# A change to a kernel

A Trainium2 kernel in Tile for eight cores. Each change is traced through the code before it is run; then its result is given, and at the end why.

## The inputs

From the reference program:

~~~python
kernel_name = 'mk_perceiver_d1_seqx_r4_47a45c'
~~~

The reference program's inputs, by name, type and shape, before any split over the cores:

~~~text
x: bfloat16 [16, 64, 256]
ctx_1024: bfloat16 [16, 256, 256]
L0_xattn_Wq: bfloat16 [256, 256]
L0_xattn_bq: bfloat16 [256]
L0_xattn_Wk: bfloat16 [256, 256]
L0_xattn_bk: bfloat16 [256]
L0_xattn_Wv: bfloat16 [256, 256]
L0_xattn_bv: bfloat16 [256]
L0_xattn_Wo: bfloat16 [256, 256]
L0_xattn_bo: bfloat16 [256]
L0_attn_W_qkv: bfloat16 [768, 256]
L0_attn_b_qkv: bfloat16 [768]
L0_attn_W_lat: bfloat16 [16, 16]
L0_attn_b_lat: bfloat16 [16]
L0_attn_W_proj: bfloat16 [256, 256]
L0_attn_b_proj: bfloat16 [256]
L0_ffn_router_w: bfloat16 [256, 8]
L0_ffn_router_b: bfloat16 [8]
L0_ffn_expert_up: bfloat16 [8, 1024, 256]
L0_ffn_expert_down: bfloat16 [8, 256, 1024]
~~~

## The kernel

This version passes the check below.

~~~python
import numpy as np
import ml_dtypes
import concourse.bass as bass
import concourse.tile as tile
from concourse import mybir
BF = mybir.dt.bfloat16
F32 = mybir.dt.float32
ACT = mybir.ActivationFunctionType
ALU = mybir.AluOpType
AX = mybir.AxisListType
NK = 256.0
EPS = 1e-5
NP = 3
MS, MA = 36.57, 0.4286
def input_shard_spec():
    ax = ("core_a", "core_b", "hbm")
    return {"x": (ax, None, None), "ctx_1024": (ax, None, None)}
def _window_counts():
    s, w = 64, 7
    half = w // 2
    cnt = np.zeros((s, s), np.float64)
    for i in range(s):
        a, b = max(0, i - half), min(s, i + half + 1)
        for k in range(a, b):
            cnt[i, k] += 1
        pad = w - (b - a)
        if pad > 0:
            cnt[i, s - 1 if a == 0 else 0] += pad
    return cnt
def _consts():
    bf = ml_dtypes.bfloat16
    p = np.arange(128)
    parts = {}
    parts["ident"] = np.eye(128)
    e = np.zeros((128, 2, 128))
    for c in range(2):
        e[p % 32 == c, c, :] = -1.0
    parts["E"] = e.reshape(128, 256)
    e2 = np.zeros((128, 2, 2, 64))
    for b in range(2):
        for c in range(2):
            e2[p % 32 == 16 * b + 2 * c, b, c, :] = -1.0
    parts["E2"] = e2.reshape(128, 256)
    isel = np.zeros((128, 2, 2, 64))
    for s in range(2):
        for g in range(4):
            for j in range(32):
                isel[32 * g + j, s, :, 32 * s + j] = 1.0
    parts["isel"] = isel.reshape(128, 256)
    cnt = _window_counts()
    lm = np.where(cnt > 0, np.log(np.maximum(cnt, 1)), -30000.0)
    hi = lm.astype(bf).astype(np.float64)
    lo = np.where(cnt > 0, lm - hi, 0.0)
    lmv = np.zeros((128, 2, 2, 64))
    for s in range(2):
        for g in range(4):
            for j in range(32):
                lmv[32 * g + j, s, 0] = hi[32 * s + j]
                lmv[32 * g + j, s, 1] = lo[32 * s + j]
    parts["lm"] = lmv.reshape(128, 256)
    parts["bm"] = (p[:, None] // 16 == np.arange(8)[None, :]).astype(np.float64)
    off, cols, o = {}, [], 0
    for k, v in parts.items():
        off[k] = o
        o += v.shape[1]
        cols.append(v)
    off["ident"] = 0
    cb = np.concatenate(cols, 1).astype(np.float32).astype(bf)
    cf = np.zeros((128, 4), np.float32)
    cf[:, 0] = np.where((p // 16) % 2 == 0, 0.25, 0.0)
    cf[:, 1] = np.where((p // 16) % 2 == 1, 0.25, 0.0)
    return cb, off, cf
def kernel(tc, ins, outs):
    nc = tc.nc
    v, a, pe, gp = nc.vector, nc.scalar, nc.tensor, nc.gpsimd
    out = outs[0]
    cb_np, off, cf_np = _consts()
    cb_d = nc.inline_tensor(cb_np, name="cb_const")
    cf_d = nc.inline_tensor(cf_np, name="cf_const")
    with tc.sbuf_pool(name="w", bufs=1) as wp, tc.sbuf_pool(name="t", bufs=2) as tp, \
            tc.psum_pool(name="big", bufs=5) as bigp, tc.psum_pool(name="sm", bufs=2) as smp, \
            tc.psum_pool(name="res", bufs=1) as resp:
        def big(shape, dt=F32):
            return bigp.tile(shape, dt, tag="big", name="big")
        def sm(shape, dt=F32):
            return smp.tile(shape, dt, tag="sm", name="sm")
        x_sb = wp.tile([128, 256], BF, name="x_sb")
        nc.sync.dma_start(out=x_sb[:], in_=ins["x"].rearrange("b s d -> (b s) d"))
        ctxT = wp.tile([128, 2, 512], BF, name="ctxT")
        nc.sync.dma_start_transpose(out=ctxT[:], in_=ins["ctx_1024"].rearrange("b s d -> (b s) d"))
        def loadw(name, key, eng, n=2):
            t = wp.tile([128, n, 256], BF, name=name)
            eng.dma_start(out=t[:], in_=ins[key].rearrange("(c p) d -> p c d", p=128))
            return t
        cb = wp.tile([128, cb_np.shape[1]], BF, name="cb")
        cf = wp.tile([128, 4], F32, name="cf")
        bqr = wp.tile([1, 256], BF, name="bqr")
        nc.scalar.dma_start(out=cb[:, 0:128], in_=cb_d[:, 0:128])
        wq = loadw("wq", "L0_xattn_Wq", nc.scalar)
        wk = loadw("wk", "L0_xattn_Wk", nc.scalar)
        nc.scalar.dma_start(out=cf[:], in_=cf_d[:, :])
        nc.scalar.dma_start(out=bqr[:], in_=ins["L0_xattn_bq"][:].unsqueeze(0))
        nc.scalar.dma_start(out=cb[:, 128:], in_=cb_d[:, 128:])
        wv = loadw("wv", "L0_xattn_Wv", nc.scalar)
        wqkv = loadw("wqkv", "L0_attn_W_qkv", nc.scalar, 6)
        wo = wp.tile([128, 2, 256], BF, name="wo")
        for r in range(2):
            nc.scalar.dma_start(out=wo[:, r, :], in_=ins["L0_xattn_Wo"].rearrange("(x r d) n -> r x d n", r=2, d=16)[r])
        ones = wp.tile([128, 256], BF, name="ones")
        v.memset(ones[:], 1.0)
        mhalf = wp.tile([128, 1], F32, name="mhalf")
        v.memset(mhalf[:], -0.5)
        ecst = wp.tile([128, 8], F32, name="ecst")
        v.memset(ecst[:], float(np.e))
        warm = wp.tile([128, 1], F32, name="warm")
        gp.tensor_tensor(out=warm[:], in0=ecst[:, 0:1], in1=mhalf[:], op=ALU.pow)
        rows = wp.tile([128, 10, 256], BF, name="rows")
        v.memset(rows[:], 0.0)
        R = {k: i for i, k in enumerate(["bl", "bv", "bo", "aq", "ak", "av", "bp", "kl", "vl", "rb"])}
        gp.dma_start(out=rows[0:1, R["bv"], :], in_=ins["L0_xattn_bv"][:].unsqueeze(0))
        gp.dma_start(out=rows[0:1, R["aq"]:R["aq"] + 3, :], in_=ins["L0_attn_b_qkv"][:].rearrange("(a c d) -> a c d", a=1, c=3))
        gp.dma_start(out=rows[0:1, R["bl"], 0:128].rearrange("p (h d) -> p h d", d=16), in_=ins["L0_attn_b_lat"][:].unsqueeze(0).unsqueeze(0).to_broadcast([1, 8, 16]))
        wl = wp.tile([128, 16], BF, name="wl")
        gp.dma_start(out=wl[:], in_=ins["L0_attn_W_lat"][:, :].unsqueeze(0).to_broadcast([8, 16, 16]))
        for k, key in (("bo", "L0_xattn_bo"), ("bp", "L0_attn_b_proj")):
            gp.dma_start(out=rows[0:1, R[k], :], in_=ins[key][:].unsqueeze(0))
        gp.dma_start(out=rows[0:1, R["rb"], 0:8], in_=ins["L0_ffn_router_b"][:].unsqueeze(0))
        rw = wp.tile([128, 2, 8], BF, name="rw")
        gp.dma_start(out=rw[:], in_=ins["L0_ffn_router_w"].rearrange("(c p) e -> p c e", p=128))
        wprojT = wp.tile([128, 2, 256], BF, name="wprojT")
        nc.sync.dma_start_transpose(out=wprojT[:], in_=ins["L0_attn_W_proj"][:, :])
        upT, dnT = [], []
        for e in range(8):
            u = wp.tile([128, 2, 1024], BF, name=f"up{e}")
            nc.sync.dma_start_transpose(out=u[:], in_=ins["L0_ffn_expert_up"][e])
            d = wp.tile([128, 8, 256], BF, name=f"dn{e}")
            nc.sync.dma_start_transpose(out=d[:], in_=ins["L0_ffn_expert_down"][e])
            upT.append(u)
            dnT.append(d)
        ident = cb[:, off["ident"]:off["ident"] + 128]
        E = cb[:, off["E"]:off["E"] + 256].rearrange("p (c k) -> p c k", c=2)
        E2 = cb[:, off["E2"]:off["E2"] + 256].rearrange("p (b c k) -> p b c k", b=2, c=2)
        isel = cb[:, off["isel"]:off["isel"] + 256].rearrange("p (s q) -> p s q", s=2)
        lm = cb[:, off["lm"]:off["lm"] + 256].rearrange("p (s h k) -> p s h k", s=2, h=2)
        bm = cb[:, off["bm"]:off["bm"] + 8]
        def row(k):
            return rows[:, R[k], :]
        def layernorm(src, name):
            st = tp.tile([128, 6], F32, tag="st", name="st")
            v.bn_stats(out=st[:], in_=src)
            mv = tp.tile([128, 2], F32, tag="mv", name="mv")
            v.bn_aggr(out=mv[:], in_=st[:])
            ve = tp.tile([128, 1], F32, tag="ve", name="ve")
            v.tensor_scalar(out=ve[:], in0=mv[:, 1:2], scalar1=EPS, scalar2=None, op0=ALU.add)
            rs = tp.tile([128, 1], F32, tag="rs", name="rs")
            gp.tensor_tensor(out=rs[:], in0=ve[:], in1=mhalf[:], op=ALU.pow)
            xh = tp.tile([128, 256], BF, tag="xh", name="xh")
            v.tensor_scalar(out=xh[:], in0=src, scalar1=mv[:, 0:1], scalar2=rs[:], op0=ALU.subtract, op1=ALU.mult)
            ps = sm([128, 2, 128], BF)
            for c in range(2):
                pe.transpose(ps[:, c, :], xh[:, c * 128:(c + 1) * 128], ident)
            xT = wp.tile([128, 2, 128], BF, name=name)
            v.tensor_copy(out=xT[:], in_=ps[:])
            return xT
        res = resp.tile([128, 256], F32, name="res")
        pe.matmul(res[:], lhsT=ident, rhs=x_sb[:], start=True, stop=True)
        xT1 = layernorm(x_sb[:], "xT1")
        def q_project(xT, wt, bias, name):
            ps = sm([128, 2, 128])
            for c in range(2):
                for kc in range(2):
                    pe.matmul(ps[:, c, :], lhsT=wt(kc, c), rhs=xT[:, kc, :], start=kc == 0, stop=False)
                pe.matmul(ps[:, c, :], lhsT=bias[:, c * 128:(c + 1) * 128], rhs=ones[0:bias.shape[0], 0:128], start=False, stop=True)
            q = wp.tile([128, 2, 2, 2, 64], BF, name=name)
            src = ps[:].rearrange("p c (b q) -> p c b q", b=2)
            v.tensor_scalar(out=q[:, :, :, 0, :], in0=src, scalar1=cf[:, 0:1], scalar2=None, op0=ALU.mult)
            a.activation(q[:, :, :, 1, :], src, ACT.Copy, scale=cf[:, 1:2])
            return q
        q1 = q_project(xT1, lambda kc, c: wq[:, kc, c * 128:(c + 1) * 128], bqr[:], "q1")
        cs = tp.tile([128, 2, 2], F32, name="cs")
        v.tensor_reduce(out=cs[:], in_=ctxT[:].rearrange("p c (b k) -> p c b k", b=2), axis=AX.X, op=ALU.add)
        csb = tp.tile([128, 2, 2], BF, name="csb")
        v.tensor_scalar(out=csb[:], in0=cs[:], scalar1=-1.0 / NK, scalar2=None, op0=ALU.mult)
        mk_ps = sm([128, 2, 2])
        for c in range(2):
            for kc in range(2):
                pe.matmul(mk_ps[:, c, :], lhsT=wk[:, kc, c * 128:(c + 1) * 128], rhs=csb[:, kc, :], start=kc == 0, stop=kc == 1)
        mk = tp.tile([128, 2, 2], F32, name="mk")
        v.tensor_copy(out=mk[:], in_=mk_ps[:])
        kT = wp.tile([128, 2, 512], BF, name="kT")
        for c in range(2):
            ps = big([128, 512])
            for kc in range(2):
                pe.matmul(ps[:], lhsT=wk[:, kc, c * 128:(c + 1) * 128], rhs=ctxT[:, kc, :], start=kc == 0, stop=kc == 1)
            a.activation(kT[:, c, 0:256], ps[:, 0:256], ACT.Identity, bias=mk[:, c, 0:1])
            v.tensor_scalar(out=kT[:, c, 256:512], in0=ps[:, 256:512], scalar1=mk[:, c, 1:2], scalar2=None, op0=ALU.add)
        thl = [wp.tile([128, 4, 32], BF, name=f"thl{b}") for b in range(2)]
        low = [wp.tile([128, 4, 2], F32, name=f"low{b}") for b in range(2)]
        for b in range(2):
            gp.memset(thl[b][:], 0.0)
        def tau(b):
            return thl[b][:, :, 0:2]
        def small(tag):
            return tp.tile([128, 4, 2], F32, tag=tag, name=tag)
        def row_max(b):
            mx = small(f"mx{b}")
            for g in range(4):
                ps = big([128, 2, 256])
                sl = slice(32 * g, 32 * g + 32)
                for c in range(2):
                    pe.matmul(ps[:, c, :], lhsT=q1[sl, c, b, :, :], rhs=kT[sl, c, b * 256:(b + 1) * 256], start=True, stop=True,
                              tile_position=(32 * g, 0))
                v.tensor_reduce(out=mx[:, g, :], in_=ps[:], axis=AX.X, op=ALU.max)
            return mx
        def first_tau(b, mx):
            v.tensor_scalar(out=low[b][:], in0=mx[:], scalar1=-1.0, scalar2=-1.0 / NK, op0=ALU.add, op1=ALU.max)
            dn = small("dn")
            v.tensor_scalar(out=dn[:], in0=mx[:], scalar1=MS, scalar2=4.0, op0=ALU.mult, op1=ALU.add)
            nu = small("nu")
            v.scalar_tensor_tensor(out=nu[:], in0=mx[:], scalar=1.0 / MS, in1=mx[:], op0=ALU.subtract, op1=ALU.mult)
            v.reciprocal(out=dn[:], in_=dn[:])
            v.scalar_tensor_tensor(out=nu[:], in0=nu[:], scalar=MA * MS, in1=dn[:], op0=ALU.mult, op1=ALU.mult)
            v.tensor_tensor(out=tau(b), in0=nu[:], in1=low[b][:], op=ALU.max)
        tauT = [None, None]
        def spread_tau(b):
            ps = sm([128, 128], BF)
            pe.transpose(ps[:], thl[b][:].rearrange("p g r -> p (g r)"), ident)
            tauT[b] = tp.tile([128, 128], BF, tag=f"tauT{b}", name="tauT")
            v.tensor_copy(out=tauT[b][:], in_=ps[:])
        def scores(b):
            pss = [big([128, 2, 2, 128]) for g in range(4)]
            for c in range(2):
                for kc in range(2):
                    k0 = b * 256 + kc * 128
                    for g in range(4):
                        sl = slice(32 * g, 32 * g + 32)
                        pe.matmul(pss[g][:, c, kc, :], lhsT=kT[sl, c, k0:k0 + 128], rhs=q1[sl, c, b, :, :], start=True, stop=False, tile_position=(32 * g, 0))
                    for g in range(4):
                        sl = slice(32 * g, 32 * g + 32)
                        pe.matmul(pss[g][:, c, kc, :], lhsT=E[sl, c, :], rhs=tauT[b][sl, :], start=False, stop=True, tile_position=(32 * g, 0))
            return pss
        def support(b, g, ps, on_dve=False):
            pt = tp.tile([128, 2, 2, 128], BF, tag=f"pt{b}{g}", name="pt")
            if on_dve:
                v.tensor_scalar(out=pt[:], in0=ps[:], scalar1=0.0, scalar2=None, op0=ALU.max)
            else:
                a.activation(pt[:], ps[:], ACT.Relu)
            ct = tp.tile([128, 2, 2, 128], BF, tag=f"ct{b}{g}", name="ct")
            v.tensor_scalar(out=ct[:], in0=pt[:], scalar1=0.0, scalar2=None, op0=ALU.is_gt)
            return pt, ct
        def sums(g, fs, pts):
            for i in range(2):
                for c in range(2):
                    for kc in range(2):
                        pe.matmul(fs[:, i, g, c:c + 1], lhsT=pts[i][:, c, kc, :], rhs=ones[:, 0:1], start=kc == 0, stop=kc == 1)
        def next_tau(b, fs, p):
            w_ = small("w_")
            cn = small("cn")
            v.reciprocal(out=cn[:], in_=fs[:, 1])
            v.scalar_tensor_tensor(out=w_[:], in0=fs[:, 0], scalar=1.0, in1=cn[:], op0=ALU.subtract, op1=ALU.mult)
            if p < NP - 2:
                l_ = small("l_")
                v.tensor_scalar(out=l_[:], in0=tau(b), scalar1=1.0 / NK, scalar2=None, op0=ALU.add)
                v.scalar_tensor_tensor(out=l_[:], in0=fs[:, 0], scalar=1.0, in1=l_[:], op0=ALU.is_ge, op1=ALU.mult)
                v.scalar_tensor_tensor(out=low[b][:], in0=l_[:], scalar=-1.0 / NK, in1=low[b][:], op0=ALU.add, op1=ALU.max)
            v.scalar_tensor_tensor(out=w_[:], in0=w_[:], scalar=1.4 if p == 0 else 1.0, in1=tau(b), op0=ALU.mult, op1=ALU.add)
            v.tensor_tensor(out=tau(b), in0=w_[:], in1=low[b][:], op=ALU.max)
        for b in range(2):
            first_tau(b, row_max(b))
            spread_tau(b)
        v17 = wp.tile([128, 4, 16, 17], BF, name="v17")
        gp.memset(v17[:], 1.0)
        for b in range(2):
            ps = big([128, 2, 256])
            for t in range(2):
                for kc in range(2):
                    pe.matmul(ps[:, t, :], lhsT=ctxT[:, kc, (b * 2 + t) * 128:(b * 2 + t + 1) * 128], rhs=wv[:, kc, :], start=kc == 0, stop=False)
                pe.matmul(ps[:, t, :], lhsT=ones[:, 0:128], rhs=row("bv"), start=False, stop=True)
            for t in range(2):
                a.copy(out=v17[:, b * 2 + t, :, 0:16], in_=ps[:, t].rearrange("p (h d) -> p h d", d=16))
        wlx = tp.tile([128, 8, 16], BF, name="wlx")
        gp.tensor_tensor(out=wlx[:], in0=wl[:].unsqueeze(1).to_broadcast([128, 8, 16]), in1=bm.unsqueeze(2).to_broadcast([128, 8, 16]), op=ALU.mult)
        bd_ps = sm([128, 128], BF)
        pe.transpose(bd_ps[:], wlx[:].rearrange("p h j -> p (h j)"), ident)
        bd = wp.tile([128, 128], BF, name="bd")
        a.copy(out=bd[:], in_=bd_ps[:])
        wT = wp.tile([128, 2, 768], BF, name="wT")
        for kc in range(2):
            for j0, nj in ((0, 4), (4, 2)):
                ps = big([128, nj, 128])
                for j in range(nj):
                    pe.matmul(ps[:, j, :], lhsT=wqkv[:, j0 + j, kc * 128:(kc + 1) * 128], rhs=ident if j0 + j < 2 else bd[:], start=True, stop=True)
                a.copy(out=wT[:, kc, j0 * 128:(j0 + nj) * 128], in_=ps[:].rearrange("p j d -> p (j d)"))
        col_ps = sm([128, 4])
        for i in range(4):
            src = row("ak" if i < 2 else "av")
            pe.matmul(col_ps[:, i:i + 1], lhsT=src[:, (i % 2) * 128:(i % 2 + 1) * 128], rhs=ones[:, 0:1], start=True, stop=True)
        col = tp.tile([128, 4], BF, name="col")
        a.copy(out=col[:], in_=col_ps[:])
        brow_ps = sm([1, 4, 128])
        for i in range(4):
            pe.matmul(brow_ps[0:1, i, :], lhsT=col[:, i:i + 1], rhs=bd[:], start=True, stop=False)
            pe.matmul(brow_ps[0:1, i, :], lhsT=ones[:, 0:1], rhs=row("bl")[:, 0:128], start=False, stop=True)
        a.copy(out=rows[0:1, R["kl"]:R["kl"] + 2, :].rearrange("p a d -> p (a d)"), in_=brow_ps[:].rearrange("p i d -> p (i d)"))
        halves = [(p, b) for p in range(NP) for b in range(2)]
        pv = {}
        def values_of(b, g, pts):
            for i in range(2):
                for c in range(2):
                    for r in range(2):
                        for kc in range(2):
                            pe.matmul(pv[b][64 * r:64 * r + 64, i, c * 4 + g, :], lhsT=pts[i][:, c, kc, 64 * r:64 * r + 64],
                                      rhs=v17[:, b * 2 + kc, 8 * c + 2 * g + r, :], start=kc == 0, stop=kc == 1, tile_position=(0, 64 * r))
        oT = wp.tile([128, 2, 2, 64], BF, name="oT")
        def cross_out(b):
            o = pv[b]
            cn = tp.tile([128, 8], F32, tag="ocn", name="ocn")
            v.reciprocal(out=cn[:], in_=o[:, 1, :, 16])
            d_ = tp.tile([128, 8], F32, tag="od", name="od")
            v.scalar_tensor_tensor(out=d_[:], in0=o[:, 0, :, 16], scalar=1.0, in1=cn[:], op0=ALU.subtract, op1=ALU.mult)
            t_ = tp.tile([128, 8, 16], F32, tag="ot", name="ot")
            v.tensor_tensor(out=t_[:], in0=o[:, 1, :, 0:16], in1=d_[:].unsqueeze(2).to_broadcast([128, 8, 16]), op=ALU.mult)
            o1 = tp.tile([128, 128], BF, tag="o1", name="o1")
            v.tensor_tensor(out=o1[:].rearrange("p (x d) -> p x d", d=16), in0=o[:, 0, :, 0:16], in1=t_[:], op=ALU.subtract)
            ps = sm([128, 128], BF)
            pe.transpose(ps[:], o1[:], ident)
            a.copy(out=oT[:, :, b, :], in_=ps[:].rearrange("p (r q) -> p r q", r=2))
        pss = {}
        with tc.manual_schedule(engines={mybir.EngineType.PE, mybir.EngineType.Activation, mybir.EngineType.DVE}):
            pss[0, 0] = scores(0)
            for i, (p, b) in enumerate(halves):
                last = p == NP - 1
                acc_ = pv.setdefault(b, None) if last else None
                if last:
                    pv[b] = sm([128, 2, 8, 17])
                else:
                    fs = sm([128, 2, 4, 2])
                for g in range(4):
                    pts = support(b, g, pss[p, b][g], on_dve=last and g == 3)
                    if g == 2 and i + 1 < len(halves):
                        n = halves[i + 1]
                        pss[n] = scores(n[1])
                    if last:
                        values_of(b, g, pts)
                    else:
                        sums(g, fs, pts)
                if last:
                    cross_out(b)
                else:
                    next_tau(b, fs, p)
                    spread_tau(b)
        pe.matmul(res[:], lhsT=ones[:, 0:128], rhs=row("bo"), start=False, stop=False, skip_group_check=True)
        for r in range(2):
            pe.matmul(res[:], lhsT=oT[:, r].rearrange("p b q -> p (b q)"), rhs=wo[:, r, :], start=False, stop=r == 1, skip_group_check=True)
        xT2 = layernorm(res[:], "xT2")
        q2 = q_project(xT2, lambda kc, c: wT[:, kc, c * 128:(c + 1) * 128], row("aq"), "q2")
        kl_ps = sm([128, 2, 128])
        for c in range(2):
            for kc in range(2):
                pe.matmul(kl_ps[:, c, :], lhsT=wT[:, kc, 256 + c * 128:256 + (c + 1) * 128], rhs=xT2[:, kc, :], start=kc == 0, stop=False)
            pe.matmul(kl_ps[:, c, :], lhsT=row("kl")[:, c * 128:(c + 1) * 128], rhs=ones[:, 0:128], start=False, stop=True)
        klT = wp.tile([128, 2, 128], BF, name="klT")
        v.tensor_copy(out=klT[:], in_=kl_ps[:])
        vl_ps = sm([128, 256])
        for kc in range(2):
            pe.matmul(vl_ps[:], lhsT=xT2[:, kc, :], rhs=wT[:, kc, 512:768], start=kc == 0, stop=False)
        pe.matmul(vl_ps[:], lhsT=ones[:, 0:128], rhs=row("vl"), start=False, stop=True)
        vl = wp.tile([128, 16, 17], BF, name="vl")
        gp.memset(vl[:], 1.0)
        a.copy(out=vl[:, :, 0:16], in_=vl_ps[:].rearrange("p (h d) -> p h d", d=16))
        mx2 = tp.tile([128, 4, 2, 2], F32, name="mx2")
        for g in range(4):
            sl = slice(32 * g, 32 * g + 32)
            ps = big([128, 2, 2, 64])
            for s in range(2):
                for hl in range(2):
                    pe.matmul(ps[:].rearrange("p b c k -> p (b c) k"), lhsT=isel[sl, s, :], rhs=lm[sl, s, hl, :].unsqueeze(1).to_broadcast([32, 4, 64]),
                              start=s + hl == 0, stop=s + hl == 2, tile_position=(32 * g, 0))
            for b in range(2):
                for c in range(2):
                    pe.matmul(ps[:, b, c, :], lhsT=q2[sl, c, b, :, :], rhs=klT[sl, c, b * 64:(b + 1) * 64], start=False, stop=True, tile_position=(32 * g, 0), skip_group_check=True)
            v.tensor_reduce(out=mx2[:, g], in_=ps[:], axis=AX.X, op=ALU.max)
        ml = wp.tile([128, 4, 32], BF, name="ml")
        gp.memset(ml[:], 0.0)
        for b in range(2):
            v.tensor_copy(out=ml[:, :, 16 * b:16 * b + 4].rearrange("p g (c h) -> p g c h", h=2)[:, :, :, 0], in_=mx2[:, :, b, :])
        ml_ps = sm([128, 128], BF)
        pe.transpose(ml_ps[:], ml[:].rearrange("p g r -> p (g r)"), ident)
        mT = tp.tile([128, 128], BF, name="mT")
        v.tensor_copy(out=mT[:], in_=ml_ps[:])
        P2 = wp.tile([128, 4, 2, 128], BF, name="P2")
        for g in range(4):
            sl = slice(32 * g, 32 * g + 32)
            ps = big([128, 2, 128])
            for b in range(2):
                pp = slice(64 * b, 64 * b + 64)
                tpos = (32 * g, 64 * b)
                for s in range(2):
                    for hl in range(2):
                        pe.matmul(ps[pp, :, :], lhsT=lm[sl, s, hl, :], rhs=isel[sl, s, :].unsqueeze(1).to_broadcast([32, 2, 128]),
                                  start=s + hl == 0, stop=s + hl == 2, tile_position=tpos)
                for c in range(2):
                    pe.matmul(ps[pp, c, :], lhsT=klT[sl, c, b * 64:(b + 1) * 64], rhs=q2[sl, c, b, :, :], start=False, stop=False, tile_position=tpos, skip_group_check=True)
                    pe.matmul(ps[pp, c, :], lhsT=E2[sl, b, c, :], rhs=mT[sl, :], start=False, stop=True, tile_position=tpos, skip_group_check=True)
            a.activation(P2[:, g], ps[:], ACT.Exp)
        gl = tp.tile([128, 1], BF, name="gl")
        a.activation(gl[:], P2[:, 3, 1, 127:128], ACT.Gelu)
        o2_ps = sm([128, 16, 17])
        for b in range(2):
            pp = slice(64 * b, 64 * b + 64)
            for h in range(16):
                c, g, r = h // 8, (h % 8) // 2, h % 2
                pe.matmul(o2_ps[pp, h, :], lhsT=P2[pp, g, c, r * 64:(r + 1) * 64], rhs=vl[pp, h, :], start=True, stop=True, tile_position=(64 * b, 64 * b))
        rd = tp.tile([128, 16], F32, name="rd")
        v.reciprocal(out=rd[:], in_=o2_ps[:, :, 16])
        o2 = tp.tile([128, 16, 16], BF, name="o2")
        v.tensor_tensor(out=o2[:], in0=o2_ps[:, :, 0:16], in1=rd[:].unsqueeze(2).to_broadcast([128, 16, 16]), op=ALU.mult)
        o2T_ps = sm([128, 2, 128], BF)
        for c in range(2):
            pe.transpose(o2T_ps[:, c, :], o2[:].rearrange("p h d -> p (h d)")[:, c * 128:(c + 1) * 128], ident)
        o2T = wp.tile([128, 2, 128], BF, name="o2T")
        v.tensor_copy(out=o2T[:], in_=o2T_ps[:])
        pe.matmul(res[:], lhsT=ones[:, 0:128], rhs=row("bp"), start=False, stop=False, skip_group_check=True)
        for c in range(2):
            pe.matmul(res[:], lhsT=o2T[:, c, :], rhs=wprojT[:, c, :], start=False, stop=c == 1, skip_group_check=True)
        xT3 = layernorm(res[:], "xT3")
        acc = wp.tile([128, 256], F32, name="acc")
        a.copy(out=acc[:], in_=res[:])
        lg_ps = sm([128, 8])
        for c in range(2):
            pe.matmul(lg_ps[:], lhsT=xT3[:, c, :], rhs=rw[:, c, :], start=c == 0, stop=False)
        pe.matmul(lg_ps[:], lhsT=ones[:, 0:128], rhs=row("rb")[:, 0:8], start=False, stop=True)
        lg = tp.tile([128, 8], F32, name="lg")
        v.tensor_copy(out=lg[:], in_=lg_ps[:])
        m8 = tp.tile([128, 8], F32, name="m8")
        v.max(out=m8[:], in_=lg[:])
        df = tp.tile([128, 8], F32, name="df")
        v.tensor_scalar(out=df[:], in0=lg[:], scalar1=m8[:, 0:1], scalar2=None, op0=ALU.subtract)
        ex = tp.tile([128, 8], F32, name="ex")
        gp.tensor_tensor(out=ex[:], in0=ecst[:], in1=df[:], op=ALU.pow)
        se = tp.tile([128, 1], F32, name="se")
        v.tensor_reduce(out=se[:], in_=ex[:], axis=AX.X, op=ALU.add)
        v.reciprocal(out=se[:], in_=se[:])
        comb = wp.tile([128, 8], F32, name="comb")
        v.scalar_tensor_tensor(out=comb[:], in0=lg[:], scalar=m8[:, 1:2], in1=ex[:], op0=ALU.is_ge, op1=ALU.mult)
        v.tensor_scalar(out=comb[:], in0=comb[:], scalar1=se[:], scalar2=None, op0=ALU.mult)
        obf = wp.tile([128, 256], BF, name="obf")
        for e in range(8):
            hs = []
            for half in range(2):
                ps = big([128, 4, 128])
                for j in range(4):
                    f0 = (half * 4 + j) * 128
                    for c in range(2):
                        pe.matmul(ps[:, j, :], lhsT=upT[e][:, c, f0:f0 + 128], rhs=xT3[:, c, :], start=c == 0, stop=c == 1)
                h = tp.tile([128, 4, 128], BF, tag=f"h{half}", name="h")
                a.activation(h[:], ps[:], ACT.Gelu)
                hs.append(h)
            y = sm([128, 256])
            for j in range(8):
                pe.matmul(y[:], lhsT=hs[j // 4][:, j % 4, :], rhs=dnT[e][:, j, :], start=j == 0, stop=j == 7)
            v.scalar_tensor_tensor(out=obf[:] if e == 7 else acc[:], in0=y[:], scalar=comb[:, e:e + 1], in1=acc[:], op0=ALU.mult, op1=ALU.add)
        every = wp.tile([128, 8, 256], BF, name="every")
        with tc.collective(replica_groups=[list(range(8))], shared_outs=[every[:]], sems=1) as cc:
            (recv,) = cc.sems
            cc.remote_dma_broadcast_einops(every[:], obf[:], remote_sem=recv, repeat="R p f -> S p R f")
            cc.wait_inc(recv, 16, acquire=[every[:]])
        nc.sync.dma_start(out=out.rearrange("(r b) s d -> (b s) r d", r=8), in_=every[:])
~~~

## The check

Each version is built for the chip and then run in the instruction-level simulator with its race detector on. The run must end, and the outputs must be finite and agree with the reference within bounds. A version can fail by a data race, a semaphore race, a deadlock, NaN or inf, wrong values, a read of memory that it has not written, or a refusal by the build. The simulator fills memory that was never written with NaN and refuses most reads of bytes that still belong to an earlier tile. Tile gives a tile its slot at its first write; tiles of one tag take their slots in the order in which the code first writes them, while other ready work may be reordered; a deadlock over slots is found when the kernel is built.

## Change 1, to the kernel above

~~~diff
--- before.py
+++ after.py
@@ -41,23 +41,15 @@
         for c in range(2):
             e2[p % 32 == 16 * b + 2 * c, b, c, :] = -1.0
     parts["E2"] = e2.reshape(128, 256)
-    isel = np.zeros((128, 2, 2, 64))
-    for s in range(2):
-        for g in range(4):
-            for j in range(32):
-                isel[32 * g + j, s, :, 32 * s + j] = 1.0
-    parts["isel"] = isel.reshape(128, 256)
+    q = np.arange(64)
+    isel = np.zeros((2, 64, 2, 64))
+    isel[:, q, :, q] = 1.0
+    parts["isel"] = isel.reshape(128, 128)
     cnt = _window_counts()
     lm = np.where(cnt > 0, np.log(np.maximum(cnt, 1)), -30000.0)
     hi = lm.astype(bf).astype(np.float64)
     lo = np.where(cnt > 0, lm - hi, 0.0)
-    lmv = np.zeros((128, 2, 2, 64))
-    for s in range(2):
-        for g in range(4):
-            for j in range(32):
-                lmv[32 * g + j, s, 0] = hi[32 * s + j]
-                lmv[32 * g + j, s, 1] = lo[32 * s + j]
-    parts["lm"] = lmv.reshape(128, 256)
+    parts["lm"] = np.tile(np.concatenate([hi, lo], 0), (1, 2))
     parts["bm"] = (p[:, None] // 16 == np.arange(8)[None, :]).astype(np.float64)
     off, cols, o = {}, [], 0
     for k, v in parts.items():
@@ -113,6 +105,7 @@
         ecst = wp.tile([128, 8], F32, name="ecst")
         v.memset(ecst[:], float(np.e))
         warm = wp.tile([128, 1], F32, name="warm")
+        a.activation(warm[:], ones[:, 0:1], ACT.Relu)
         gp.tensor_tensor(out=warm[:], in0=ecst[:, 0:1], in1=mhalf[:], op=ALU.pow)
         rows = wp.tile([128, 10, 256], BF, name="rows")
         v.memset(rows[:], 0.0)
@@ -140,8 +133,8 @@
         ident = cb[:, off["ident"]:off["ident"] + 128]
         E = cb[:, off["E"]:off["E"] + 256].rearrange("p (c k) -> p c k", c=2)
         E2 = cb[:, off["E2"]:off["E2"] + 256].rearrange("p (b c k) -> p b c k", b=2, c=2)
-        isel = cb[:, off["isel"]:off["isel"] + 256].rearrange("p (s q) -> p s q", s=2)
-        lm = cb[:, off["lm"]:off["lm"] + 256].rearrange("p (s h k) -> p s h k", s=2, h=2)
+        isel = cb[:, off["isel"]:off["isel"] + 128]
+        lm = cb[:, off["lm"]:off["lm"] + 128]
         bm = cb[:, off["bm"]:off["bm"] + 8]
         def row(k):
             return rows[:, R[k], :]
@@ -178,9 +171,12 @@
             return q
         q1 = q_project(xT1, lambda kc, c: wq[:, kc, c * 128:(c + 1) * 128], bqr[:], "q1")
         cs = tp.tile([128, 2, 2], F32, name="cs")
-        v.tensor_reduce(out=cs[:], in_=ctxT[:].rearrange("p c (b k) -> p c b k", b=2), axis=AX.X, op=ALU.add)
+        junk = tp.tile([128, 256], BF, name="junk")
+        for b in range(2):
+            for c in range(2):
+                a.activation(junk[:], ctxT[:, c, b * 256:(b + 1) * 256], ACT.Copy, scale=-1.0 / NK, accum_out=cs[:, c, b:b + 1])
         csb = tp.tile([128, 2, 2], BF, name="csb")
-        v.tensor_scalar(out=csb[:], in0=cs[:], scalar1=-1.0 / NK, scalar2=None, op0=ALU.mult)
+        v.tensor_copy(out=csb[:], in_=cs[:])
         mk_ps = sm([128, 2, 2])
         for c in range(2):
             for kc in range(2):
@@ -239,35 +235,34 @@
                         sl = slice(32 * g, 32 * g + 32)
                         pe.matmul(pss[g][:, c, kc, :], lhsT=E[sl, c, :], rhs=tauT[b][sl, :], start=False, stop=True, tile_position=(32 * g, 0))
             return pss
-        def support(b, g, ps, on_dve=False):
+        def kept(b, g, ps, on_dve=False):
             pt = tp.tile([128, 2, 2, 128], BF, tag=f"pt{b}{g}", name="pt")
             if on_dve:
                 v.tensor_scalar(out=pt[:], in0=ps[:], scalar1=0.0, scalar2=None, op0=ALU.max)
             else:
                 a.activation(pt[:], ps[:], ACT.Relu)
+            return pt
+        def support(b, g, pt):
             ct = tp.tile([128, 2, 2, 128], BF, tag=f"ct{b}{g}", name="ct")
             v.tensor_scalar(out=ct[:], in0=pt[:], scalar1=0.0, scalar2=None, op0=ALU.is_gt)
-            return pt, ct
+            return ct
         def sums(g, fs, pts):
             for i in range(2):
                 for c in range(2):
                     for kc in range(2):
                         pe.matmul(fs[:, i, g, c:c + 1], lhsT=pts[i][:, c, kc, :], rhs=ones[:, 0:1], start=kc == 0, stop=kc == 1)
-        def next_tau(b, fs, p):
-            w_ = small("w_")
-            cn = small("cn")
-            v.reciprocal(out=cn[:], in_=fs[:, 1])
-            v.scalar_tensor_tensor(out=w_[:], in0=fs[:, 0], scalar=1.0, in1=cn[:], op0=ALU.subtract, op1=ALU.mult)
+        def newton(b, fs, p):
+            cn, w_, l_, lw = small("cn"), small("w_"), small("l_"), small("lw")
+            yield v.reciprocal(out=cn[:], in_=fs[:, 1])
+            yield v.scalar_tensor_tensor(out=w_[:], in0=fs[:, 0], scalar=1.0, in1=cn[:], op0=ALU.subtract, op1=ALU.mult)
+            yield v.scalar_tensor_tensor(out=w_[:], in0=w_[:], scalar=1.4 if p == 0 else 1.0, in1=tau(b), op0=ALU.mult, op1=ALU.add)
+            v.tensor_scalar(out=l_[:], in0=tau(b), scalar1=1.0 / NK, scalar2=None, op0=ALU.add)
+            yield v.tensor_tensor(out=tau(b), in0=w_[:], in1=low[b][:], op=ALU.max)
             if p < NP - 2:
-                l_ = small("l_")
-                v.tensor_scalar(out=l_[:], in0=tau(b), scalar1=1.0 / NK, scalar2=None, op0=ALU.add)
-                v.scalar_tensor_tensor(out=l_[:], in0=fs[:, 0], scalar=1.0, in1=l_[:], op0=ALU.is_ge, op1=ALU.mult)
-                v.scalar_tensor_tensor(out=low[b][:], in0=l_[:], scalar=-1.0 / NK, in1=low[b][:], op0=ALU.add, op1=ALU.max)
-            v.scalar_tensor_tensor(out=w_[:], in0=w_[:], scalar=1.4 if p == 0 else 1.0, in1=tau(b), op0=ALU.mult, op1=ALU.add)
-            v.tensor_tensor(out=tau(b), in0=w_[:], in1=low[b][:], op=ALU.max)
+                v.scalar_tensor_tensor(out=lw[:], in0=fs[:, 0], scalar=1.0, in1=l_[:], op0=ALU.is_ge, op1=ALU.mult)
+                yield v.scalar_tensor_tensor(out=low[b][:], in0=lw[:], scalar=-1.0 / NK, in1=low[b][:], op0=ALU.add, op1=ALU.max)
         for b in range(2):
             first_tau(b, row_max(b))
-            spread_tau(b)
         v17 = wp.tile([128, 4, 16, 17], BF, name="v17")
         gp.memset(v17[:], 1.0)
         for b in range(2):
@@ -325,33 +320,57 @@
             ps = sm([128, 128], BF)
             pe.transpose(ps[:], o1[:], ident)
             a.copy(out=oT[:, :, b, :], in_=ps[:].rearrange("p (r q) -> p r q", r=2))
-        pss = {}
+        def steps(gen, n=1):
+            for _ in range(n):
+                next(gen, None)
         with tc.manual_schedule(engines={mybir.EngineType.PE, mybir.EngineType.Activation, mybir.EngineType.DVE}):
-            pss[0, 0] = scores(0)
+            spread_tau(0)
+            pss = scores(0)
+            spread_tau(1)
+            upd, ub = None, 0
             for i, (p, b) in enumerate(halves):
                 last = p == NP - 1
-                acc_ = pv.setdefault(b, None) if last else None
+                nxt = halves[i + 1][1] if i + 1 < len(halves) else None
                 if last:
                     pv[b] = sm([128, 2, 8, 17])
                 else:
                     fs = sm([128, 2, 4, 2])
-                for g in range(4):
-                    pts = support(b, g, pss[p, b][g], on_dve=last and g == 3)
-                    if g == 2 and i + 1 < len(halves):
-                        n = halves[i + 1]
-                        pss[n] = scores(n[1])
-                    if last:
-                        values_of(b, g, pts)
-                    else:
-                        sums(g, fs, pts)
+                add = (lambda g, pts: values_of(b, g, pts)) if last else (lambda g, pts: sums(g, fs, pts))
+                pt, ct = [None] * 4, [None] * 4
+                up = upd if upd is not None else iter(())
+                pt[0] = kept(b, 0, pss[0])
+                steps(up, 2)
+                ct[0] = support(b, 0, pt[0])
+                steps(up, 2)
+                pt[1] = kept(b, 1, pss[1])
+                ct[1] = support(b, 1, pt[1])
+                add(0, (pt[0], ct[0]))
+                add(1, (pt[1], ct[1]))
+                if upd is not None and nxt is not None:
+                    spread_tau(nxt)
+                pt[2] = kept(b, 2, pss[2])
+                ct[2] = support(b, 2, pt[2])
+                steps(up, 9)
+                add(2, (pt[2], ct[2]))
+                old = pss
+                if nxt is not None:
+                    pss = scores(nxt)
+                pt[3] = kept(b, 3, old[3], on_dve=nxt is None)
+                ct[3] = support(b, 3, pt[3])
+                add(3, (pt[3], ct[3]))
+                upd = None if last else newton(b, fs, p)
                 if last:
                     cross_out(b)
-                else:
-                    next_tau(b, fs, p)
-                    spread_tau(b)
         pe.matmul(res[:], lhsT=ones[:, 0:128], rhs=row("bo"), start=False, stop=False, skip_group_check=True)
         for r in range(2):
             pe.matmul(res[:], lhsT=oT[:, r].rearrange("p b q -> p (b q)"), rhs=wo[:, r, :], start=False, stop=r == 1, skip_group_check=True)
+        ml = wp.tile([128, 4, 32], BF, name="ml")
+        gp.memset(ml[:], 0.0)
+        nat = []
+        for g in range(4):
+            ps = big([128, 2, 2, 64])
+            pe.matmul(ps[:].rearrange("p b c k -> p (b c) k"), lhsT=isel, rhs=lm[:, 0:64].unsqueeze(1).to_broadcast([128, 4, 64]), start=True, stop=True)
+            nat.append(ps)
         xT2 = layernorm(res[:], "xT2")
         q2 = q_project(xT2, lambda kc, c: wT[:, kc, c * 128:(c + 1) * 128], row("aq"), "q2")
         kl_ps = sm([128, 2, 128])
@@ -368,37 +387,29 @@
         vl = wp.tile([128, 16, 17], BF, name="vl")
         gp.memset(vl[:], 1.0)
         a.copy(out=vl[:, :, 0:16], in_=vl_ps[:].rearrange("p (h d) -> p h d", d=16))
-        mx2 = tp.tile([128, 4, 2, 2], F32, name="mx2")
         for g in range(4):
             sl = slice(32 * g, 32 * g + 32)
-            ps = big([128, 2, 2, 64])
-            for s in range(2):
-                for hl in range(2):
-                    pe.matmul(ps[:].rearrange("p b c k -> p (b c) k"), lhsT=isel[sl, s, :], rhs=lm[sl, s, hl, :].unsqueeze(1).to_broadcast([32, 4, 64]),
-                              start=s + hl == 0, stop=s + hl == 2, tile_position=(32 * g, 0))
+            ps = nat[g]
             for b in range(2):
                 for c in range(2):
                     pe.matmul(ps[:, b, c, :], lhsT=q2[sl, c, b, :, :], rhs=klT[sl, c, b * 64:(b + 1) * 64], start=False, stop=True, tile_position=(32 * g, 0), skip_group_check=True)
-            v.tensor_reduce(out=mx2[:, g], in_=ps[:], axis=AX.X, op=ALU.max)
-        ml = wp.tile([128, 4, 32], BF, name="ml")
-        gp.memset(ml[:], 0.0)
-        for b in range(2):
-            v.tensor_copy(out=ml[:, :, 16 * b:16 * b + 4].rearrange("p g (c h) -> p g c h", h=2)[:, :, :, 0], in_=mx2[:, :, b, :])
+            v.tensor_reduce(out=ml[:, g, :].rearrange("p (b r) -> p b r", b=2)[:, :, 0:4].rearrange("p b (c h) -> p b c h", h=2)[:, :, :, 0], in_=ps[:], axis=AX.X, op=ALU.max)
         ml_ps = sm([128, 128], BF)
         pe.transpose(ml_ps[:], ml[:].rearrange("p g r -> p (g r)"), ident)
         mT = tp.tile([128, 128], BF, name="mT")
         v.tensor_copy(out=mT[:], in_=ml_ps[:])
         P2 = wp.tile([128, 4, 2, 128], BF, name="P2")
+        tra = []
+        for g in range(4):
+            ps = big([128, 2, 128])
+            pe.matmul(ps[:], lhsT=lm, rhs=isel.unsqueeze(1).to_broadcast([128, 2, 128]), start=True, stop=True)
+            tra.append(ps)
         for g in range(4):
             sl = slice(32 * g, 32 * g + 32)
-            ps = big([128, 2, 128])
+            ps = tra[g]
             for b in range(2):
                 pp = slice(64 * b, 64 * b + 64)
                 tpos = (32 * g, 64 * b)
-                for s in range(2):
-                    for hl in range(2):
-                        pe.matmul(ps[pp, :, :], lhsT=lm[sl, s, hl, :], rhs=isel[sl, s, :].unsqueeze(1).to_broadcast([32, 2, 128]),
-                                  start=s + hl == 0, stop=s + hl == 2, tile_position=tpos)
                 for c in range(2):
                     pe.matmul(ps[pp, c, :], lhsT=klT[sl, c, b * 64:(b + 1) * 64], rhs=q2[sl, c, b, :, :], start=False, stop=False, tile_position=tpos, skip_group_check=True)
                     pe.matmul(ps[pp, c, :], lhsT=E2[sl, b, c, :], rhs=mT[sl, :], start=False, stop=True, tile_position=tpos, skip_group_check=True)
~~~

### Trace

1. Hunks in order.
   - `_consts`: `isel` becomes 128x128 and `lm` 128x128 (hi rows over lo rows).
   - `warm` gains an ACT write.
   - The `isel` and `lm` views shrink to 128 columns.
   - `cs` now comes from four ACT `accum_out` copies through `junk`; `csb` is a plain copy.
   - `support` splits into `kept` and `support`.
   - `next_tau` becomes the generator `newton`, with new tags `l_` and `lw`. It holds `fs` (PSUM tag `sm`, 2 slots).
   - `spread_tau` moves inside the manual schedule, and the half loop is rewritten over tags `sm`, `big`, `pt`, `ct`.
   - `nat` (4 `big`) is opened early, `ml` is written directly by the max reduce, and `tra` (4 `big`) is opened ahead.

2. Constants: does the new `isel` still select?
   - `isel[:, q, :, q] = 1.0` sets row hl*64+q, columns q and 64+q.
   - `nat` gives out[m,k] = hi[m%64,k] + lo[m%64,k], the former sum.
   - `tra` with `lhsT=lm` gives out[64b+k, n] = lm(n%64, k), also the former sum.
   - Offsets are ident 0, E 128, E2 384, isel 640, lm 768, bm 896, end 904. The slices `+128` agree.

3. `cs`: four accumulations write cs[:, c, b], covering all (c,b). The scale -1/256 is applied before the sum, so `csb` is the same mean. The accumulator output is F32 and `junk` is [128,256], matching the input. The ScalarE page allows an accumulator output. `warm` is written by ACT and then by GpSimd, a tracked write-after-write that nothing reads.

4. `big` in the half loop: can `scores(nxt)` get four of five slots? At that line the old four are held. `kept` 0, 1 and 2 stand earlier on ACT, so three are freed and the fifth is free. old[3] keeps its own slot until `pt[3]`. Four are available, and no cycle forms here.

5. `newton`: where does each `next` stop?
   - next 1 emits the reciprocal, which reads fs[:,1].
   - next 2 emits `w_`, which reads fs[:,0].
   - next 3 emits the 1.4 step.
   - next 4 emits `l_`, then `tau`.
   - next 5, only for p < NP-2 = 1, emits `lw` with `in0=fs[:, 0]`, then `low`.
   So for p = 0 the last reader of `fs` is in the fifth step. For p = 1 it is in the second.

6. `sm` slots, first trips by hand.
   - i=0 (p=0,b=0): `upd` is None. `spread_tau(0)` and `spread_tau(1)` used and freed their tiles before. `add(0)` first writes fs0, taking slot A. `spread_tau` is skipped because `upd` is None. At the end `upd = newton(0, fs0, 0)`.
   - i=1 (p=0,b=1): `steps(up, 2)` runs twice, so nexts 1 to 4 are issued and `tau(0)` is new. `add(0, ...)` first writes fs1, taking slot B. A is still held because `lw` has yet to read fs0.
   - Next, `if upd is not None and nxt is not None: spread_tau(nxt)` with nxt = 0 opens a third `sm` tile for `pe.transpose(ps[:], ...)`.

7. Can A or B come free for that transpose?
   - B is fs1. Its remaining sums `add(2)` and `add(3)` come after the transpose on PE, and its newton reads come in i=2. It cannot be freed first.
   - A is fs0, freed by `lw`, emitted by `steps(up, 9)`. That line stands after `spread_tau(nxt)`, `kept(b, 2, ...)` and `support(b, 2, ...)`.
   - On DVE the code order is `v.tensor_copy(out=tauT[b][:], in_=ps[:])`, then `ct[2]`, then `lw`. The tensor_copy reads the transpose's result.

8. The loop is therefore: the transpose waits for slot A; slot A waits for `lw`; `lw` stands behind the tauT copy on DVE; the copy waits for the transpose. The escape would be DVE running `lw` ahead of the copy. The block is `tc.manual_schedule(engines={PE, Activation, DVE})`, which names both PE and DVE, so code order is read as fixed on them. The Trainium skill's PSUM page calls the VectorE queue strict FIFO, so nothing at run time would reorder it either. The implementation of `manual_schedule` is not printed; its name and its engine list are the ground for this reading.

9. Later trips.
   - i=2 has `upd = newton(1, fs1, 0)`, again p = 0, so the same shape recurs.
   - i=3 and i=4 run p = 1 newtons, whose `fs` reads end at next 2, before `spread_tau`; one slot is free.
   - i=5 has nxt None and no spread.
   The former code finished `next_tau` before `spread_tau`, so it had only one `fs` alive there.

10. Values: at p = 0 `tau` is now maxed with the old `low`, and `low` is raised afterwards. p = 1 takes the raised bound. That is a slightly different iterate but still bounded; the size of the effect cannot be summed on paper and looks small. `l_` is computed before `tau` is overwritten, so it reads the old tau.

11. `nat` and `tra`: is the accumulation sound? A full 128-row write with start sets the bits of all 256 columns on every quadrant, and the later start=False matmuls add. Four `nat` tiles fit in five slots, and q2, kl and vl use `sm`. `tra[0]` takes the spare slot; `tra[1..3]` wait for the `nat` reduces, which precede `ml_ps`. No cycle. A full-array write and the 32-row tile that follows are not row tiles of one tiling mode.

12. The `ml` reduce output: [128,16x2] cut to 0:4, then (c h) with h = 0, gives [128,2,2] at columns 16b+2c, which `E2` selects. The memset of the whole `ml` comes first, as a tracked dependency. A max into bf16 sums nothing.

13. Weighing: the constants, the mean, the `big` slots and the mask accumulation close. The `sm` tag needs three live tiles at i=1 with two slots, and the releasing read stands behind the waiting copy on a fixed-order engine. This is met when slots are assigned, before any value exists. The forecast is a slot deadlock found at build; the residual doubt is whether manual scheduling pins DVE order.

Verdict before the run: it deadlocks (chance of passing: 8 in 100).

### Result

The version deadlocked.

~~~text
concourse.bass_interp.DeadlockException: Deadlock detected!
Tile sm_525 (needed by I-526, InstMatmult from kernel.py::223) is waiting for a slot of tag 'sm' (without tag= or offset=, a tile's tag is its name) of pool 'sm' (bufs=2); all of that tag's slots are held by sm_406, sm_491.
If the tiles on a line above must be live at the same time, raise bufs= for their tag or give some of them another tag.
Core 0, ins I-528, InstTensorCopy from kernel.py::225 deadlocked waiting for instruction I-526, InstMatmult from kernel.py::223 to complete in instruction I-528
Core 0, ins I-532, InstTensorScalarPtr from kernel.py::247 deadlocked waiting for instruction I-528, InstTensorCopy from kernel.py::225 to start in instruction I-532
Core 0, ins I-533, InstTensorScalarPtr from kernel.py::262 deadlocked waiting for instruction I-532, InstTensorScalarPtr from kernel.py::247 to start in instruction I-533
Core 0, ins I-534, InstTensorScalarPtr from kernel.py::263 deadlocked waiting for instruction I-533, InstTensorScalarPtr from kernel.py::262 to complete in instruction I-534
Core 0, ins I-535, InstMatmult from kernel.py::253 deadlocked waiting for instruction I-526, InstMatmult from kernel.py::223 to start in instruction I-535
Core 0, ins I-536, InstMatmult from kernel.py::253 deadlocked waiting for instruction I-535, InstMatmult from kernel.py::253 to start in instruction I-536
Core 0, ins I-537, InstMatmult from kernel.py::253 deadlocked waiting for instruction I-536, InstMatmult from kernel.py::253 to start in instruction I-537
Core 0, ins I-539, InstMatmult from kernel.py::253 deadlocked waiting for instruction I-532, InstTensor
~~~

## Why change 1 failed

Another version passed the same check. Against the failing version:

~~~diff
--- before.py
+++ after.py
@@ -155,8 +155,6 @@
             xT = wp.tile([128, 2, 128], BF, name=name)
             v.tensor_copy(out=xT[:], in_=ps[:])
             return xT
-        res = resp.tile([128, 256], F32, name="res")
-        pe.matmul(res[:], lhsT=ident, rhs=x_sb[:], start=True, stop=True)
         xT1 = layernorm(x_sb[:], "xT1")
         def q_project(xT, wt, bias, name):
             ps = sm([128, 2, 128])
@@ -219,7 +217,7 @@
             v.tensor_tensor(out=tau(b), in0=nu[:], in1=low[b][:], op=ALU.max)
         tauT = [None, None]
         def spread_tau(b):
-            ps = sm([128, 128], BF)
+            ps = resp.tile([128, 128], BF, tag="res", name="res")
             pe.transpose(ps[:], thl[b][:].rearrange("p g r -> p (g r)"), ident)
             tauT[b] = tp.tile([128, 128], BF, tag=f"tauT{b}", name="tauT")
             v.tensor_copy(out=tauT[b][:], in_=ps[:])
@@ -317,7 +315,7 @@
             v.tensor_tensor(out=t_[:], in0=o[:, 1, :, 0:16], in1=d_[:].unsqueeze(2).to_broadcast([128, 8, 16]), op=ALU.mult)
             o1 = tp.tile([128, 128], BF, tag="o1", name="o1")
             v.tensor_tensor(out=o1[:].rearrange("p (x d) -> p x d", d=16), in0=o[:, 0, :, 0:16], in1=t_[:], op=ALU.subtract)
-            ps = sm([128, 128], BF)
+            ps = resp.tile([128, 128], BF, tag="res", name="res")
             pe.transpose(ps[:], o1[:], ident)
             a.copy(out=oT[:, :, b, :], in_=ps[:].rearrange("p (r q) -> p r q", r=2))
         def steps(gen, n=1):
@@ -361,9 +359,11 @@
                 upd = None if last else newton(b, fs, p)
                 if last:
                     cross_out(b)
-        pe.matmul(res[:], lhsT=ones[:, 0:128], rhs=row("bo"), start=False, stop=False, skip_group_check=True)
+        res = resp.tile([128, 256], F32, tag="res", name="res")
+        pe.matmul(res[:], lhsT=ident, rhs=x_sb[:], start=True, stop=False)
+        pe.matmul(res[:], lhsT=ones[:, 0:128], rhs=row("bo"), start=False, stop=False)
         for r in range(2):
-            pe.matmul(res[:], lhsT=oT[:, r].rearrange("p b q -> p (b q)"), rhs=wo[:, r, :], start=False, stop=r == 1, skip_group_check=True)
+            pe.matmul(res[:], lhsT=oT[:, r].rearrange("p b q -> p (b q)"), rhs=wo[:, r, :], start=False, stop=r == 1)
         ml = wp.tile([128, 4, 32], BF, name="ml")
         gp.memset(ml[:], 0.0)
         nat = []
~~~

The message says `sm_525`, needed by I-526, the `pe.transpose` in `spread_tau`, cannot get a slot because `sm_406` and `sm_491` hold both (`bufs=2`). These are `fs` of i=0 and i=1: every earlier `sm` tile has had its last read by then, and the gap of 85 between the two names fits the 84 tiles and instructions that i=0 creates after its `fs`.

At i=1 `steps(up, 2)` runs twice, so four `next` calls are issued. The fifth, `v.scalar_tensor_tensor(out=lw[:], in0=fs[:, 0], ...)`, still has to read the old `fs`. `add(0, ...)` has already opened the second `fs`. `spread_tau(nxt)` then asks for a third tile, while `steps(up, 9)` comes later.

The chain is printed: I-528, the copy after the transpose, waits for I-526; I-532 (line 247, the `is_gt` of `ct[2]`) waits for I-528 to start; I-533 (line 262, `lw`, the read that would free a slot) waits for I-532. The deciding rule comes from the message: two slots, and DVE instructions kept in code order.

In the passing kernel `next_tau` issued all its reads of `fs` before `spread_tau`.

The repair gives the transposes of `spread_tau` and `cross_out` the `resp` slot, `tag="res"`, so that at i=1 only the two `fs` tiles need `sm`. As `resp` has `bufs=1`, the long-lived `res` also had to move after the loop. This is a cure: the circular wait is gone.

On a chip. The build stops while the instructions are being ordered, so no program exists and nothing reaches a chip.

The trace in hindsight. The forecast was right. Steps 6 to 8 decided it: three live `sm` tiles at i=1, with the freeing read behind the waiting copy. The printed chain I-526, I-528, I-532, I-533 follows that order.

Step 1 is false in "with new tags `l_` and `lw`": the earlier `next_tau` already had `small("l_")`, so only `lw` is new. Nothing later rests on it.

Step 8 rested on a guess about `manual_schedule`, whose code is not printed. "I-532 ... waiting for instruction I-528 ... to start" settles that DVE order was kept here. The recurrence at i=2 in step 9 and the value effect in step 10 were not run in this version.

To carry over. When a tile's last read is delayed into a later trip under a manual schedule, count the live tiles of its tag at each new first write, and check that the freeing read does not stand behind work waiting for that write.
